# A change to a kernel

A Trainium2 kernel in Tile for eight cores. Each change is traced through the code before it is run; then its result is given, and at the end why.

## The inputs

From the reference program:

~~~python
kernel_name = 'mk_adaln_d1_jaxref_r4_376f7b'
~~~

The reference program's inputs, by name, type and shape, before any split over the cores:

~~~text
L0_attn_x: bfloat16 [1, 2048, 512]
L0_attn_Q_w: bfloat16 [16, 512, 128]
L0_attn_Q_b: bfloat16 [16, 128]
L0_attn_K_w: bfloat16 [16, 512, 128]
L0_attn_K_b: bfloat16 [16, 128]
L0_attn_V_w: bfloat16 [16, 512, 128]
L0_attn_V_b: bfloat16 [16, 128]
L0_attn_O_w: bfloat16 [16, 128, 512]
L0_attn_O_b: bfloat16 [512]
L0_ffn_Wr: bfloat16 [512, 64]
L0_ffn_router_bias: bfloat16 [64]
L0_ffn_Wg: bfloat16 [64, 512, 128]
L0_ffn_Wu: bfloat16 [64, 512, 128]
L0_ffn_Wd: bfloat16 [64, 128, 512]
L0_ffn_Sg: bfloat16 [2, 512, 512]
L0_ffn_Su: bfloat16 [2, 512, 512]
L0_ffn_Sd: bfloat16 [2, 512, 512]
L0_c: bfloat16 [1, 512]
L0_wmod: bfloat16 [512, 3072]
~~~

## The kernel

This version passes the check below.

~~~python
import math
import concourse.bass as bass
from concourse import mybir
from concourse.libnrt import PhysicalAddress
from concourse.replica_groups import get_dma_mask_from_physical, logical_to_physical_core_id
BF = mybir.dt.bfloat16
FH = mybir.dt.float16
F32 = mybir.dt.float32
I32 = mybir.dt.int32
I16 = mybir.dt.int16
AF = mybir.ActivationFunctionType
ALU = mybir.AluOpType
AX = mybir.AxisListType
G8 = [list(range(8))]
ALL = ("core_a", "core_b", "hbm")
def input_shard_spec():
    s = {}
    for n in ("Q", "K", "V"):
        s[f"L0_attn_{n}_w"] = (ALL, None, None)
        s[f"L0_attn_{n}_b"] = (ALL, None)
    for n in ("Wg", "Wu", "Wd"):
        s[f"L0_ffn_{n}"] = (ALL, None, None)
    return s
def kernel(tc, ins, outs):
    nc = tc.nc
    pid = nc.sync.partition_id()
    with tc.sbuf_pool(name="fl", bufs=1) as flp:
        flag = flp.tile([1, 1], I32, name="flag")
        body(tc, ins, outs, pid, flag, False)
        v = nc.values_load(flag[0:1, 0:1], min_val=0, max_val=1)
        with tc.If(v > 0):
            body(tc, ins, outs, pid, flag, True)
def body(tc, ins, outs, pid, flag, slow):
    nc = tc.nc
    V, S, P, T = nc.vector, nc.scalar, nc.gpsimd, nc.tensor
    out = outs[0]
    g = lambda n: ins["L0_" + n]
    x = g("attn_x")
    d_all = nc.dram_tensor("d_alls" if slow else "d_all", [2048, 512], FH)
    d_snd = nc.dram_tensor("d_snds" if slow else "d_snd", [2048, 512], BF)
    SC = 1.0 / math.sqrt(128.0)
    with tc.sbuf_pool(name="c", bufs=1) as c, tc.sbuf_pool(name="w", bufs=1 if slow else 2) as w, \
         tc.sbuf_pool(name="rg", bufs=1) as rg, tc.sbuf_pool(name="fw", bufs=3) as fw, tc.sbuf_pool(name="pp", bufs=1 if slow else 4) as pp, \
         tc.psum_pool(name="psS", bufs=3) as psS, tc.psum_pool(name="psO", bufs=2) as psO, tc.psum_pool(name="psM", bufs=3) as psM:
        def mm(shape=(128, 512), dt=F32):
            return psM.tile(list(shape), dt, name="mm", tag="mm")
        cT = c.tile([128, 4], BF, name="cT")
        nc.scalar.dma_start(out=cT[:], in_=g("c")[0].rearrange("(p k) -> p k", k=4))
        xc = [rg.tile([128, 4, 512], BF, name=f"xc{j}", offset=24576 + 4096 * j) for j in range(4)]
        xv = x[0].rearrange("(j t p) d -> j p t d", p=128, t=4)
        nc.sync.dma_start(out=xc[0][:, 0:2], in_=xv[0][:, 0:2])
        nc.sync.dma_start(out=xc[0][:, 2:4], in_=xv[0][:, 2:4])
        wm = [rg.tile([128, 4, 1024], BF, name="wma", offset=0), rg.tile([128, 4, 2048], BF, name="wmb", offset=8192)]
        wmv = g("wmod").rearrange("(p k) n -> p k n", k=4)
        nc.sync.dma_start(out=wm[0][:], in_=wmv[:, :, 0:1024])
        wq = rg.tile([128, 2, 4, 128], BF, name="wq", offset=82176)
        wk = rg.tile([128, 2, 4, 128], BF, name="wk", offset=84224)
        wv = rg.tile([128, 2, 4, 128], BF, name="wv", offset=86272)
        for wt, n in ((wq, "Q"), (wk, "K"), (wv, "V")):
            nc.sync.dma_start(out=wt[:], in_=g(f"attn_{n}_w").rearrange("h (p k) d -> p h k d", k=4))
        nc.sync.dma_start(out=xc[1][:], in_=xv[1])
        bc = c.tile([128, 3, 2], BF, name="bc")
        with nc.allow_non_contiguous_dma(reason="small"):
            for i, n in enumerate("QKV"):
                nc.scalar.dma_start(out=bc[:, i, :], in_=g(f"attn_{n}_b").rearrange("h d -> d h"))
        for j in range(2, 4):
            nc.sync.dma_start(out=xc[j][:], in_=xv[j])
        nc.sync.dma_start(out=wm[1][:], in_=wmv[:, :, 1024:3072])
        hs = c.tile([128, 2, 4, 256], BF, name="hs")
        xo = hs[:, 0].rearrange("p (a c) b -> p a (c b)", a=2)
        for j in range(4):
            nc.sync.dma_start(out=xo[(j % 2) * 64:(j % 2) * 64 + 64, j // 2, :],
                              in_=x[0][bass.ds(pid * 64 + 512 * j, 64), :])
        obc = c.tile([128, 4], BF, name="obc")
        nc.sync.dma_start(out=obc[:], in_=g("attn_O_b").rearrange("(p k) -> p k", k=4))
        rbb = c.tile([128, 64], BF, name="rbb")
        nc.sync.dma_start(out=rbb[:], in_=g("ffn_router_bias")[:].unsqueeze(0).to_broadcast([128, 64]))
        wr = c.tile([128, 4, 64], BF, name="wr")
        nc.sync.dma_start(out=wr[:], in_=g("ffn_Wr").rearrange("(p k) e -> p k e", k=4))
        ow = c.tile([128, 16, 512], BF, name="ow")
        nc.sync.dma_start(out=ow[:], in_=g("attn_O_w").rearrange("h d m -> d h m"))
        if not slow:
            zt = c.tile([128, 512], BF, name="zt")
            P.memset(zt[:], 0.0)
            nc.sync.dma_start(out=d_snd[:, :].rearrange("(t p) d -> p t d", p=128), in_=zt[:].unsqueeze(1).to_broadcast([128, 16, 512]))
        ident = c.tile([128, 128], BF, name="ident")
        ones = c.tile([128, 128], BF, name="ones")
        V.memset(ones[:], 1.0)
        identh = c.tile([128, 128], FH, name="identh")
        P.affine_select(out=ident[:], in_=ones[:], pattern=[[1, 128]], compare_op=ALU.is_equal, fill=0.0, base=0, channel_multiplier=-1)
        V.tensor_copy(identh[:], ident[:])
        T1 = c.tile([128, 128], BF, name="T1")
        P.affine_select(out=T1[:], in_=ones[:], pattern=[[1, 128]], compare_op=ALU.is_ge, fill=0.0, base=0, channel_multiplier=-1)
        P.memset(T1[0:64, 64:128], 0.0)
        T2 = c.tile([128, 128], BF, name="T2")
        P.memset(T2[:], 0.0)
        P.memset(T2[0:64, 0:64], 1.0)
        P.memset(T2[64:128, 64:128], 1.0)
        T3 = c.tile([128, 128], BF, name="T3")
        P.memset(T3[:], 0.0)
        P.memset(T3[0:64, 64:128], 1.0)
        i16_ = c.tile([128, 16], I32, name="i16_")
        P.iota(i16_[:], pattern=[[1, 16]], base=0, channel_multiplier=0)
        io64 = c.tile([128, 64], F32, name="io64")
        P.iota(io64[:], pattern=[[1, 64]], base=0, channel_multiplier=0, allow_small_or_imprecise_dtypes=True)
        iop = c.tile([128, 1], F32, name="iop")
        P.iota(iop[:], pattern=[[0, 1]], base=0, channel_multiplier=1, allow_small_or_imprecise_dtypes=True)
        if slow:
            io2k = c.tile([128, 2048], I16, name="io2k")
            P.iota(io2k[:], pattern=[[1, 2048]], base=0, channel_multiplier=0, allow_small_or_imprecise_dtypes=True)
        hib = c.tile([128, 2, 64], BF, name="hib")
        P.iota(hib[:].rearrange("p a (r e) -> p a r e", e=8), pattern=[[8, 2], [1, 8], [0, 8]], base=0, channel_multiplier=0, allow_small_or_imprecise_dtypes=True)
        I16_8 = c.tile([128, 16, 8], I16, name="I16_8")
        P.iota(I16_8[:], pattern=[[8, 16], [0, 8]], base=0, channel_multiplier=0)
        I8_64 = c.tile([128, 8, 64], I16, name="I8_64")
        P.iota(I8_64[:], pattern=[[1, 8], [0, 64]], base=0, channel_multiplier=0)
        pm = c.tile([128, 1], I32, name="pm")
        P.iota(pm[:], pattern=[[0, 1]], base=0, channel_multiplier=1)
        pm8 = c.tile([128, 1], I32, name="pm8")
        V.tensor_scalar(out=pm8[:], in0=pm[:], scalar1=7, scalar2=None, op0=ALU.bitwise_and)
        pd8 = c.tile([128, 1], I32, name="pd8")
        V.tensor_scalar(out=pd8[:], in0=pm[:], scalar1=3, scalar2=None, op0=ALU.arith_shift_right)
        Em = c.tile([128, 8, 128], BF, name="Em")
        P.memset(Em[:], 0.0)
        with nc.allow_low_precision(reason="zeros and ones"):
            for s2 in range(8):
                V.tensor_tensor(out=Em[:, s2, :].rearrange("p (a b) -> p a b", b=8)[:, :, s2], in0=i16_[:], in1=pd8[:].to_broadcast([128, 16]), op=ALU.is_equal)
        mk2 = c.tile([128, 8], F32, name="mk2")
        V.tensor_tensor(out=mk2[:], in0=i16_[:, 0:8], in1=pm8[:].to_broadcast([128, 8]), op=ALU.is_equal)
        mk1 = c.tile([128, 8], F32, name="mk1")
        V.tensor_copy(mk1[:], mk2[:])
        TT = c.tile([128, 2, 128], BF, name="TT")
        P.affine_select(out=TT[:, 0, :], in_=ones[:], pattern=[[1, 128]], compare_op=ALU.is_ge, fill=0.0, base=-1, channel_multiplier=-1)
        P.affine_select(out=TT[:, 1, :], in_=ones[:], pattern=[[1, 128]], compare_op=ALU.is_ge, fill=0.0, base=0, channel_multiplier=-1)
        nhalf = c.tile([128, 4], F32, name="nhalf")
        P.memset(nhalf[:], -0.5)
        none_ = c.tile([128, 1], F32, name="none_")
        P.memset(none_[:], -1.0)
        th = w.tile([128, 4], F32, name="th")
        S.activation(th[:], cT[:], AF.Tanh, scale=0.5)
        cs = c.tile([128, 4], F32, name="cs")
        V.tensor_scalar(out=cs[:], in0=th[:], scalar1=0.5, scalar2=0.5, op0=ALU.mult, op1=ALU.add)
        V.tensor_tensor(out=cs[:], in0=cs[:], in1=cT[:], op=ALU.mult)
        csh = c.tile([128, 4, 2], BF, name="csh")
        V.tensor_copy(csh[:, :, 0], cs[:])
        V.tensor_tensor(out=csh[:, :, 1], in0=cs[:], in1=csh[:, :, 0], op=ALU.subtract)
        def st4(ap):
            return ap.rearrange("q (p k) -> q p k", k=4)
        def modcol(vec, add1, name):
            r = c.tile([128, 4], F32, name=name)
            ps = mm((128, 4, 2))
            for dc in range(4):
                for k in range(4):
                    T.matmul(ps[:, dc, :], lhsT=st4(wm[vec > 1][:, k, vec % 2 * 512 if vec < 2 else vec * 512 - 1024:][:, 0:512])[:, :, dc],
                             rhs=csh[:, k, :], start=(k == 0), stop=(k == 3))
            t0 = w.tile([128, 4], F32, name="mct")
            V.tensor_scalar(out=t0[:], in0=ps[:, :, 0], scalar1=add1, scalar2=None, op0=ALU.add)
            V.tensor_tensor(out=r[:], in0=t0[:], in1=ps[:, :, 1], op=ALU.add)
            return r
        sa = modcol(0, 0.0, "sa")
        ca = modcol(1, 1.0, "ca")
        hT = rg.tile([128, 4, 2048], FH, name="hT", offset=40960)
        qT = rg.tile([128, 2, 2048], FH, name="qT", offset=57344)
        kT = rg.tile([128, 2, 2048], FH, name="kT", offset=65536)
        va = rg.tile([128, 16, 2, 130], FH, name="va", offset=73728)
        P.memset(va[:, :, :, 128:130], 1.0)
        bcf = c.tile([128, 3, 2], F32, name="bcf")
        qbf, kbf, vbf = bcf[:, 0], bcf[:, 1], bcf[:, 2]
        ri_all = c.tile([128, 32], F32, name="ri_all")
        def rstd_of(mv, n):
            ve = w.tile([128, 4], F32, name="ve")
            P.tensor_scalar(out=ve[:, 0:n], in0=mv[:, 0:n, 1], scalar1=1e-5, scalar2=None, op0=ALU.add)
            rs = w.tile([128, 4], F32, name="rs")
            P.tensor_tensor(out=rs[:, 0:n], in0=ve[:, 0:n], in1=nhalf[:, 0:n], op=ALU.pow)
            return rs
        def affine(dst, src, sc, bi, act):
            if act:
                S.activation(dst, src, AF.Identity, scale=sc, bias=bi)
            elif sc is None:
                V.tensor_scalar(out=dst, in0=src, scalar1=bi, scalar2=None, op0=ALU.add)
            else:
                V.tensor_scalar(out=dst, in0=src, scalar1=sc, scalar2=bi, op0=ALU.mult, op1=ALU.add)
        def ln1(j):
            st = w.tile([128, 4, 6], F32, name="st")
            mv = w.tile([128, 4, 2], F32, name="mv")
            for t in range(4):
                V.bn_stats(st[:, t, :], xc[j][:, t, :])
                V.bn_aggr(mv[:, t, :], st[:, t, :])
            if j == 0:
                rs2 = [rstd_of(mv[:, 0:2, :], 2), rstd_of(mv[:, 2:4, :], 2)]
                rs = [rs2[t // 2][:, t % 2:t % 2 + 1] for t in range(4)]
            else:
                rs4 = rstd_of(mv, 4)
                rs = [rs4[:, t:t + 1] for t in range(4)]
            xh = rg.tile([128, 4, 512], FH, name=f"xh{j}", offset=88320 + 4096 * (j % 2))
            for t in range(4):
                V.tensor_scalar(out=xh[:, t, :], in0=xc[j][:, t, :], scalar1=mv[:, t, 0:1], scalar2=rs[t],
                                op0=ALU.subtract, op1=ALU.mult)
            return xh
        def stage1(j, xh):
            js = slice(j * 512, j * 512 + 512)
            def tr(k):
                ps = mm((128, 512), FH)
                for t in range(4):
                    T.transpose(ps[:, t * 128:t * 128 + 128], st4(xh[:, t, :])[:, :, k], identh[:])
                affine(hT[:, k, js], ps[:], ca[:, k:k + 1], sa[:, k:k + 1], k % 2 == 0 if j < 3 else False)
            def qk(h, wt, bf, dst, act):
                ps = mm()
                for k in range(4):
                    T.matmul(ps[:], lhsT=wt[:, h, k, :], rhs=hT[:, k, js], start=(k == 0), stop=(k == 3))
                if act:
                    S.activation(dst[:, h, js], ps[:], AF.Identity, bias=bf[:, h:h + 1])
                else:
                    affine(dst[:, h, js], ps[:], None, bf[:, h:h + 1], False)
            def vu(t2):
                ps = mm()
                for t in (2 * t2, 2 * t2 + 1):
                    for k in range(4):
                        T.matmul(ps[:, (t % 2) * 256:(t % 2) * 256 + 256], lhsT=hT[:, k, j * 512 + t * 128: j * 512 + t * 128 + 128],
                                 rhs=wv[:, :, k, :], start=(k == 0), stop=(k == 3))
                dst = va[:, 4 * j + 2 * t2:4 * j + 2 * t2 + 2, :, 0:128]
                src = ps[:].rearrange("p (t h d) -> p t h d", t=2, h=2)
                if t2 == 0 and j < 2:
                    S.copy(dst, src)
                else:
                    V.tensor_copy(dst, src)
            u = [lambda k=k: tr(k) for k in range(4)]
            u += [lambda: qk(0, wq, qbf, qT, j < 2), lambda: qk(0, wk, kbf, kT, False), lambda: vu(0), lambda: vu(1),
                  lambda: qk(1, wq, qbf, qT, j < 2), lambda: qk(1, wk, kbf, kT, False)]
            return u
        snd = [c.tile([128, 8, 2, 2, 64], FH, name=f"snd{a}") for a in range(2)]
        def attn_out(j, h, On):
            ps = mm((128, 512), FH)
            for b in range(4):
                T.transpose(ps[:, b * 128:b * 128 + 128], On[b // 2][:, b % 2, :], identh[:])
            affine(snd[j // 2][:, :, h, j % 2, :], ps[:].rearrange("p (r i) -> p r i", r=8), None, vbf[:, h:h + 1], False)
        def evac_O(j, h, O, bb, On):
            c0 = (j * 2 + h) * 4 + 2 * bb
            V.reciprocal(ri_all[:, c0:c0 + 2], O[:, :, 128])
            for b in range(2):
                if b == 0:
                    S.activation(On[:, b, :], O[:, b, 0:128], AF.Copy, scale=ri_all[:, c0 + b:c0 + b + 1])
                else:
                    V.tensor_scalar(out=On[:, b, :], in0=O[:, b, 0:128], scalar1=ri_all[:, c0 + b:c0 + b + 1], scalar2=None, op0=ALU.mult)
        def attn(j, h):
            groups = [[(4 * j, 0, 0)], [(4 * j + 1, 128, 0), (4 * j + 3, 384, 384)], [(4 * j + 2, 256, 0)]]
            groups += [[(kb, 0, 0)] for kb in range(4 * j)]
            last = {b: len(groups) - 1 for b in range(2)}
            st = {"O": None, "seen": set()}
            def score(gr):
                tot = gr[-1][2] + 512 - gr[-1][1]
                Sp = psS.tile([128, 512], F32, name="Sp", tag="Sp")
                for kb, qs, off in gr:
                    T.matmul(Sp[:, off:off + 512 - qs], lhsT=kT[:, h, kb * 128:kb * 128 + 128],
                             rhs=qT[:, h, j * 512 + qs:j * 512 + 512], start=True, stop=True)
                Pt = pp.tile([128, 512], FH, name="Pt")
                S.activation(Pt[:, 0:tot], Sp[:, 0:tot], AF.Exp, scale=SC, bias=none_[:])
                for kb, qs, off in gr:
                    if kb >= 4 * j:
                        P.affine_select(out=Pt[:, off:off + 128], in_=Pt[:, off:off + 128], pattern=[[1, 128]],
                                        compare_op=ALU.is_ge, fill=0.0, base=0, channel_multiplier=-1)
                return Pt
            def value(gi, gr, Pt):
                if st["O"] is None:
                    st["O"] = [psO.tile([128, 2, 130], F32, name="O", tag="O") for _ in range(2)]
                O = st["O"]
                for kb, qs, off in gr:
                    for b in range(qs // 128, 4):
                        bb = b // 2
                        T.matmul(O[bb][:, b % 2, 0:129], lhsT=Pt[:, off + b * 128 - qs:off + b * 128 - qs + 128],
                                 rhs=va[:, kb, h, 0:129], start=bb not in st["seen"], stop=(gi == len(groups) - 1),
                                 skip_group_check=True)
                        st["seen"].add(bb)
            def fin_():
                On = [w.tile([128, 2, 128], FH, name=f"On{bb}", tag="On", bufs=4) for bb in range(2)]
                for bb in range(2):
                    evac_O(j, h, st["O"][bb], bb, On[bb])
                return On
            return groups, score, value, fin_
        def attn_all(j, fill):
            seq = []
            for h in range(2):
                groups, score, value, fin_ = attn(j, h)
                for gi, gr in enumerate(groups):
                    seq.append((h, gi, gr, score, value, fin_, gi == len(groups) - 1))
            AHEAD = 3
            Pts = {}
            pend = []
            nf = 0
            for i in range(len(seq) + AHEAD):
                if i < len(seq):
                    h, gi, gr, score, value, fin_, lst = seq[i]
                    Pts[i] = score(gr)
                if i >= AHEAD:
                    h, gi, gr, score, value, fin_, lst = seq[i - AHEAD]
                    value(gi, gr, Pts.pop(i - AHEAD))
                    if pend and i - AHEAD >= pend[0][2] + 3:
                        h0, On, _ = pend.pop(0)
                        attn_out(j, h0, On)
                    if lst:
                        pend.append((h, fin_(), i - AHEAD))
                want = (i + 1) * len(fill) // len(seq)
                while nf < min(want, len(fill)):
                    fill[nf]()
                    nf += 1
            for h0, On, _ in pend:
                attn_out(j, h0, On)
        def attn_slow(j, h):
            On = [w.tile([128, 2, 128], FH, name=f"On{bb}", tag="On", bufs=4) for bb in range(2)]
            for b in range(4):
                n = (4 * j + b + 1) * 128
                q0 = j * 512 + b * 128
                Ss = rg.tile([128, 2048], F32, name=f"Ss{j}{h}{b}", offset=88320)
                for o in range(0, n, 512):
                    m = min(512, n - o)
                    Sp = psS.tile([128, 512], F32, name="Sp", tag="Sp")
                    T.matmul(Sp[:, 0:m], lhsT=qT[:, h, q0:q0 + 128], rhs=kT[:, h, o:o + m], start=True, stop=True)
                    V.tensor_scalar(out=Ss[:, o:o + m], in0=Sp[:, 0:m], scalar1=SC, scalar2=None, op0=ALU.mult)
                P.affine_select(out=Ss[:, n - 128:n], in_=Ss[:, n - 128:n], pattern=[[-1, 128]], compare_op=ALU.is_ge,
                                fill=-100000.0, base=0, channel_multiplier=1)
                mx = w.tile([128, 1], F32, name="mx")
                V.tensor_reduce(out=mx[:], in_=Ss[:, 0:n], axis=AX.X, op=ALU.max)
                V.tensor_scalar(out=mx[:], in0=mx[:], scalar1=-1.0, scalar2=None, op0=ALU.mult)
                Pq = pp.tile([128, 2048], FH, name="Pq")
                S.activation(Pq[:, 0:n], Ss[:, 0:n], AF.Exp, bias=mx[:])
                O = psO.tile([128, 2, 130], F32, name="O", tag="O")
                for kb in range(n // 128):
                    ps = mm((128, 512), FH)
                    T.transpose(ps[:, 0:128], Pq[:, kb * 128:kb * 128 + 128], identh[:])
                    pT = w.tile([128, 128], FH, name="pT")
                    V.tensor_copy(pT[:], ps[:, 0:128])
                    T.matmul(O[:, 0, 0:129], lhsT=pT[:], rhs=va[:, kb, h, 0:129], start=(kb == 0), stop=(kb == n // 128 - 1))
                V.reciprocal(ri_all[:, b:b + 1], O[:, 0, 128:129])
                V.tensor_scalar(out=On[b // 2][:, b % 2, :], in0=O[:, 0, 0:128], scalar1=ri_all[:, b:b + 1], scalar2=None, op0=ALU.mult)
            attn_out(j, h, On)
        rows = c.tile([128, 5, 512], F32, name="rows")
        ga, gb, cbB, sbB = (rows[:, i, :] for i in range(4))
        rowd = nc.dram_tensor("rowds" if slow else "rowd", [5, 512], F32)
        def modrows():
            mc = c.tile([128, 5, 4], F32, name="mc")
            for i, vec in ((0, 2), (1, 5)):
                r = modcol(vec, 0.0, f"g{vec}")
                m1 = w.tile([128, 4], F32, name="m1")
                V.scalar_tensor_tensor(out=m1[:], in0=r[:], scalar=-1.0, in1=r[:], op0=ALU.mult, op1=ALU.max)
                V.tensor_scalar(out=m1[:], in0=m1[:], scalar1=0.25, scalar2=None, op0=ALU.max)
                m2 = w.tile([128, 4], F32, name="m2")
                V.tensor_scalar(out=m2[:], in0=r[:], scalar1=0.0, scalar2=2.0, op0=ALU.is_ge, op1=ALU.mult)
                V.scalar_tensor_tensor(out=mc[:, i, :], in0=m2[:], scalar=-1.0, in1=m1[:], op0=ALU.add, op1=ALU.mult)
            V.tensor_copy(mc[:, 2, :], modcol(4, 1.0, "cb")[:])
            V.tensor_copy(mc[:, 3, :], modcol(3, 0.0, "sb")[:])
            V.tensor_tensor(out=mc[:, 4, :], in0=mc[:, 0, :], in1=obc[:], op=ALU.mult)
            nc.sync.dma_start(out=rowd[:, :].rearrange("v (p k) -> p v k", k=4), in_=mc[:])
            nc.sync.dma_start(out=rows[:].rearrange("p v d -> p (v d)"), in_=rowd[:, :].flatten().unsqueeze(0).to_broadcast([128, 2560]))
        owf = ow[:].bitcast(FH)
        sdf, edf = [None], [None]
        def fold_o():
            for r in range(16):
                (V if r % 2 else P).tensor_tensor(out=owf[:, r, :], in0=ow[:, r, :], in1=ga, op=ALU.mult)
        def fold_s():
            sdf[0] = sd[:].bitcast(FH)
            for s_ in range(2):
                for hc in range(4):
                    V.tensor_tensor(out=sdf[0][:, s_, hc, :], in0=sd[:, s_, hc, :], in1=gb, op=ALU.mult)
        def fold_e():
            edf[0] = ed[:].bitcast(FH)
            for e in range(8):
                V.tensor_tensor(out=edf[0][:, e, :], in0=ed[:, e, :], in1=gb, op=ALU.mult)
        def xb_prep():
            for a in range(2):
                P.tensor_tensor(out=xb[:, a, :], in0=rows[:, 4, :], in1=xo[:, a, :], op=ALU.add)
            V.tensor_copy(rb[:], rbb[:])
        rc = [c.tile([128, 8, 2, 2, 64], FH, name=f"rc{a}") for a in range(2)]
        xb = c.tile([128, 2, 512], F32, name="xb")
        x2 = [c.tile([128, 512], F32, name=f"x2_{a}") for a in range(2)]
        n2 = [c.tile([128, 512], FH, name=f"n2_{a}") for a in range(2)]
        h2T = c.tile([128, 4, 256], FH, name="h2T")
        GS = [c.tile([128, 8, 8], F32, name=f"GS{a}") for a in range(2)]
        GR = [c.tile([128, 8, 8], F32, name=f"GR{a}") for a in range(2)]
        rb = c.tile([128, 64], F32, name="rb")
        lg = [c.tile([128, 68], F32, name=f"lg{a}") for a in range(2)]
        for a in range(2):
            P.memset(lg[a][:, 64:68], 1e30)
        rc8 = [c.tile([128, 8], BF, name=f"rc8_{a}") for a in range(2)]
        def exch(o, i, shared, pat, kind):
            with tc.collective(replica_groups=G8, shared_outs=[shared], sems=1) as cc:
                (r,) = cc.sems
                cc.remote_dma_broadcast_einops(o, i, remote_sem=r, **{kind: pat})
                cc.wait_inc(r, 16, acquire=[shared])
        def a2a(a):
            exch(rc[a][:].rearrange("p r h j i -> p r (h j i)"), snd[a][:].rearrange("p r h j i -> p r (h j i)"),
                 rc[a][:], "R p S f -> S p R f", "rearrange")
        def owner(a, mid=None):
            ps = mm()
            for r in range(8):
                for h in range(2):
                    T.matmul(ps[:], lhsT=rc[a][:, r, h].rearrange("p j i -> p (j i)"), rhs=(owf if a else ow)[:, 2 * r + h, :],
                             start=(r == 0 and h == 0), stop=(r == 7 and h == 1))
            if a:
                V.tensor_tensor(out=x2[a][:], in0=ps[:], in1=xb[:, a, :], op=ALU.add)
            else:
                V.tensor_tensor(out=x2[a][:], in0=ps[:], in1=ga, op=ALU.mult)
                V.tensor_tensor(out=x2[a][:], in0=x2[a][:], in1=xb[:, a, :], op=ALU.add)
            st = w.tile([128, 1, 6], F32, name="st2")
            mv = w.tile([128, 1, 2], F32, name="mv2")
            V.bn_stats(st[:, 0, :], x2[a][:])
            V.bn_aggr(mv[:, 0, :], st[:, 0, :])
            rs = rstd_of(mv, 1)
            t1 = fw.tile([128, 512], F32, name="t1", tag="f512")
            V.scalar_tensor_tensor(out=t1[:], in0=x2[a][:], scalar=mv[:, 0, 0:1], in1=cbB, op0=ALU.subtract, op1=ALU.mult)
            h2f = fw.tile([128, 512], F32, name="h2f", tag="f512")
            V.scalar_tensor_tensor(out=h2f[:], in0=t1[:], scalar=rs[:, 0:1], in1=sbB, op0=ALU.mult, op1=ALU.add)
            S.copy(n2[a][:], h2f[:])
            hl = w.tile([128, 512], FH, name="hl")
            V.tensor_tensor(out=hl[:], in0=h2f[:], in1=n2[a][:], op=ALU.subtract)
            if mid:
                mid()
            pth = mm((128, 512), FH)
            ptl = mm((128, 512), FH)
            for src, pt in ((n2[a], pth), (hl, ptl)):
                for k in range(4):
                    T.transpose(pt[:, k * 128:k * 128 + 128], st4(src[:])[:, :, k], identh[:])
            hh = h2T[:, :, a * 128:a * 128 + 128]
            S.copy(hh, pth[:].rearrange("p (k t) -> p k t", k=4))
            hl2 = w.tile([128, 4, 128], FH, name="hl2")
            V.tensor_copy(hl2[:], ptl[:].rearrange("p (k t) -> p k t", k=4))
            lp = mm((128, 64))
            for k in range(4):
                T.matmul(lp[:], lhsT=hh[:, k, :], rhs=wr[:, k, :], start=(k == 0), stop=False)
            for k in range(4):
                T.matmul(lp[:], lhsT=hl2[:, k, :], rhs=wr[:, k, :], start=False, stop=(k == 3))
            V.tensor_tensor(out=lg[a][:, 0:64], in0=lp[:], in1=rb[:], op=ALU.add)
            m8 = w.tile([128, 8], F32, name="m8")
            V.max(m8[:], lg[a][:, 0:64])
            m8b = w.tile([128, 8], F32, name="m8b")
            P.memset(m8b[:, 4:8], 1e30)
            V.tensor_copy(m8b[:, 0:4], m8[:, 0:4])
            rp = w.tile([128, 68], F32, name="rp")
            V.match_replace(rp[:], m8b[:], lg[a][:], -3e38)
            mk = w.tile([128, 64], F32, name="mk")
            V.tensor_scalar(out=mk[:], in0=rp[:, 0:64], scalar1=-3e38, scalar2=None, op0=ALU.is_equal)
            if not slow:
                with nc.allow_low_precision(reason="counts up to 4"):
                    V.tensor_reduce(out=rc8[a][:], in_=mk[:].rearrange("p (c e) -> p c e", e=8), axis=AX.X, op=ALU.add)
            nm = w.tile([128, 1], F32, name="nm")
            V.tensor_scalar(out=nm[:], in0=m8[:, 0:1], scalar1=-1.0, scalar2=None, op0=ALU.mult)
            ee = w.tile([128, 64], F32, name="ee")
            S.activation(ee[:], lg[a][:, 0:64], AF.Exp, bias=nm[:])
            e4 = w.tile([128, 4], F32, name="e4")
            den = w.tile([128, 1], F32, name="den")
            S.activation(e4[:], m8[:, 0:4], AF.Exp, bias=nm[:], accum_out=den[:])
            rd = w.tile([128, 1], F32, name="rd")
            V.reciprocal(rd[:], den[:])
            V.tensor_scalar(out=ee[:], in0=ee[:], scalar1=rd[:], scalar2=1e-30, op0=ALU.mult, op1=ALU.max)
            V.tensor_tensor(out=GS[a][:].rearrange("p r e -> p (r e)"), in0=ee[:], in1=mk[:], op=ALU.mult)
            dv = d_all[a * 1024:(a + 1) * 1024, :].rearrange("(r p) d -> p r d", p=128)
            with tc.collective(replica_groups=G8, shared_outs=[GR[a][:], d_all[a * 1024:(a + 1) * 1024, :]], sems=2) as cc:
                cc.remote_dma_broadcast_einops(GR[a][:], GS[a][:], remote_sem=cc.sems[0], rearrange="R p S e -> S p R e")
                cc.remote_dma_broadcast_einops(dv, n2[a][:], remote_sem=cc.sems[1], repeat="R p d -> S p R d")
                cc.wait_inc(cc.sems[0], 16, acquire=[GR[a][:]])
                cc.wait_inc(cc.sems[1], 16, acquire=[d_all[a * 1024:(a + 1) * 1024, :]])
        ps_s = {}
        A_ = [rg.tile([128, 8, 128], BF, name=f"A{a}", offset=82176 + 2048 * a) for a in range(2)]
        B_ = [rg.tile([128, 4, 8, 64], BF, name=f"B{a}", offset=86272 + 4096 * a) for a in range(2)]
        Ms = [c.tile([128, 8], BF, name=f"Ms{a}") for a in range(2)]
        def tables(a):
            M = w.tile([128, 8, 8], BF, name="M")
            V.tensor_scalar(out=M[:], in0=GR[a][:], scalar1=0.0, scalar2=None, op0=ALU.is_gt)
            pp_ = mm((128, 8, 8))
            T.matmul(pp_[:], lhsT=T1[:], rhs=M[:], start=True, stop=False)
            for r in range(8):
                T.matmul(pp_[:], lhsT=T3[:], rhs=M[:, r:r + 1, :].to_broadcast([128, 8, 8]), start=False, stop=(a == 0 and r == 7))
                if r < 7:
                    T.matmul(pp_[:, r + 1:8, :], lhsT=T2[:], rhs=M[:, r:r + 1, :].to_broadcast([128, 7 - r, 8]), start=False, stop=False)
            if a == 0:
                with nc.allow_low_precision(reason="small counts"):
                    V.tensor_reduce(out=Ms[0][:], in_=M[:].rearrange("p r e -> p e r"), axis=AX.X, op=ALU.add)
            else:
                T.matmul(pp_[:], lhsT=ones[:], rhs=Ms[0][:].unsqueeze(1).to_broadcast([128, 8, 8]), start=False, stop=True)
            pq_ = mm((128, 8, 8))
            for e in range(8):
                T.matmul(pq_[:], lhsT=TT[:, 0, :], rhs=M[:, :, e:e + 1].to_broadcast([128, 8, 8]), start=(e == 0), stop=(e == 7))
                if e < 7:
                    T.matmul(pq_[:, :, e + 1:8], lhsT=ident[:], rhs=M[:, :, e:e + 1].to_broadcast([128, 8, 7 - e]), start=False, stop=False)
            sf = w.tile([128, 64], F32, name="sf")
            V.tensor_tensor(out=sf[:].rearrange("p (r e) -> p r e", e=8), in0=pp_[:], in1=M[:], op=ALU.mult)
            pq = w.tile([128, 64], BF, name="pq")
            S.copy(pq[:].rearrange("p (r e) -> p r e", e=8), pq_[:])
            si = w.tile([128, 64], I16, name="si")
            V.tensor_scalar(out=si[:], in0=sf[:], scalar1=-1.0, scalar2=None, op0=ALU.add)
            lo = w.tile([128, 64], I16, name="lo")
            V.tensor_scalar(out=lo[:], in0=si[:], scalar1=7, scalar2=None, op0=ALU.bitwise_and)
            hi = w.tile([128, 64], I16, name="hi")
            V.tensor_tensor(out=hi[:], in0=si[:], in1=lo[:], op=ALU.subtract)
            gr = w.tile([128, 64], BF, name="gr")
            P.tensor_copy(gr[:], GR[a][:].rearrange("p r e -> p (r e)"))
            Bt = w.tile([128, 8, 64], BF, name="Bt")
            V.tensor_tensor(out=Bt[:], in0=lo[:].unsqueeze(1).to_broadcast([128, 8, 64]), in1=I8_64[:], op=ALU.is_equal)
            S.activation(B_[a][:, 1].rearrange("p s e -> p (s e)"), Bt[:].rearrange("p s e -> p (s e)"), AF.Copy, scale=iop[:])
            V.tensor_tensor(out=A_[a][:].rearrange("p r (s e) -> p r s e", e=8),
                            in0=hi[:].rearrange("p (r e) -> p r e", e=8).unsqueeze(2).to_broadcast([128, 8, 16, 8]),
                            in1=I16_8[:].unsqueeze(1).to_broadcast([128, 8, 16, 8]), op=ALU.is_equal)
            for v, t_ in ((0, hib[:, a, :]), (2, gr[:]), (3, pq[:])):
                V.tensor_tensor(out=B_[a][:, v], in0=Bt[:], in1=t_.unsqueeze(1).to_broadcast([128, 8, 64]), op=ALU.mult)
        X_ = []
        def xpart(a):
            if a == 0:
                X_.append(psS.tile([128, 4, 8, 8], F32, name="X", tag="Sp"))
            for r in range(8):
                T.matmul(X_[0][:], lhsT=A_[a][:, r, :], rhs=B_[a][:, :, :, r * 8:r * 8 + 8], start=(a == 0 and r == 0), stop=(a == 1 and r == 7))
        def xtable():
            Xm = w.tile([128, 4, 8, 8], BF, name="Xm")
            V.tensor_tensor(out=Xm[:], in0=X_[0][:], in1=mk1[:].unsqueeze(1).unsqueeze(1).to_broadcast([128, 4, 8, 8]), op=ALU.mult)
            Y = mm((128, 4, 8))
            for s2 in range(8):
                T.matmul(Y[:], lhsT=Em[:, s2, :], rhs=Xm[:, :, s2, :], start=(s2 == 0), stop=(s2 == 7))
            Z = c.tile([128, 4, 8], F32, name="Z")
            V.tensor_copy(Z[:], Y[:])
            rid = c.tile([128, 8], F32, name="rid")
            idx = c.tile([128, 8], I32, name="idx")
            V.scalar_tensor_tensor(out=idx[:], in0=Z[:, 0], scalar=128.0, in1=Z[:, 1], op0=ALU.mult, op1=ALU.add)
            if slow:
                V.tensor_copy(rid[:], idx[:])
            dst = c.tile([128, 8], I32, name="dst")
            if not slow:
                em_ = w.tile([128, 8], F32, name="em_")
                V.tensor_scalar(out=em_[:], in0=Z[:, 2], scalar1=0.0, scalar2=4096.0, op0=ALU.is_le, op1=ALU.mult)
                V.tensor_tensor(out=em_[:], in0=em_[:], in1=Z[:, 3], op=ALU.add)
                V.scalar_tensor_tensor(out=dst[:], in0=Z[:, 0], scalar=128.0, in1=em_[:], op0=ALU.mult, op1=ALU.add)
            return Z, rid, idx, dst
        tot = c.tile([128, 2, 8], F32, name="tot")
        Dm = [c.tile([128, 8, 128], BF, name=f"Dm{a}") for a in range(2)] if not slow else None
        def totals():
            for a in range(2):
                ps = mm((128, 8))
                T.matmul(ps[:], lhsT=ones[:], rhs=rc8[a][:], start=True, stop=True)
                V.tensor_copy(tot[:, a, :], ps[:])
        def dmat(a):
            for c2 in range(4):
                ps = mm((128, 2, 2, 128))
                for ci in range(2):
                    T.matmul(ps[:, ci].rearrange("p u t -> p (u t)"), lhsT=rc8[a][:, 2 * c2 + ci:2 * c2 + ci + 1].to_broadcast([128, 128]),
                             rhs=TT[:].rearrange("p u t -> p (u t)"), start=True, stop=True)
                se = w.tile([128, 2, 2, 128], FH, name="se")
                S.copy(se[:], ps[:])
                le = w.tile([128, 2, 128], FH, name="le")
                V.tensor_scalar(out=le[:], in0=se[:, :, 0, :], scalar1=iop[:], scalar2=None, op0=ALU.is_le)
                V.scalar_tensor_tensor(out=Dm[a][:, 2 * c2:2 * c2 + 2, :], in0=se[:, :, 1, :], scalar=iop[:], in1=le[:], op0=ALU.is_gt, op1=ALU.mult)
        def late_loads():
            for t_, n in ((sg, "Sg"), (su, "Su"), (sd, "Sd")):
                nc.sync.dma_start(out=t_[:], in_=g("ffn_" + n).rearrange("s (p k) h -> p s k h", k=4) if n != "Sd" else g("ffn_Sd").rearrange("s (k p) h -> p s k h", p=128))
            nc.sync.dma_start(out=eg[:], in_=g("ffn_Wg").rearrange("e (p k) h -> p e k h", k=4))
            nc.sync.dma_start(out=eu[:], in_=g("ffn_Wu").rearrange("e (p k) h -> p e k h", k=4))
            nc.sync.dma_start(out=ed[:], in_=g("ffn_Wd").rearrange("e p d -> p e d"))
        xh_ = ln1(0)
        P.tensor_copy(bcf[:], bc[:])
        for u in stage1(0, xh_):
            u()
        for j in range(4):
            fill = []
            if j < 3:
                xh_ = ln1(j + 1)
                fill = stage1(j + 1, xh_)
            if j == 1:
                fill += [modrows, xb_prep]
            if j == 3:
                sg = rg.tile([128, 2, 4, 512], BF, name="sg", offset=0)
                su = rg.tile([128, 2, 4, 512], BF, name="su", offset=8192)
                sd = rg.tile([128, 2, 4, 512], BF, name="sd", offset=16384)
                eg = rg.tile([128, 8, 4, 128], BF, name="eg", offset=24576)
                eu = rg.tile([128, 8, 4, 128], BF, name="eu", offset=32768)
                ed = rg.tile([128, 8, 512], BF, name="ed", offset=40960)
                late_loads()
                a2a(0)
                fill = [lambda: owner(0)] + [lambda: None] * 2 + [fold_o] + [lambda: None] + [fold_s]
            if slow:
                if j < 3:
                    for u in fill:
                        u()
                for h in range(2):
                    attn_slow(j, h)
                if j == 3:
                    for u in fill:
                        u()
            else:
                attn_all(j, fill)
        def silu_mul(gp, up, dst, n):
            tt = w.tile([128, 256], F32, name="tt")
            S.activation(tt[:, 0:n], gp, AF.Tanh, scale=0.5)
            t2 = w.tile([128, 256], F32, name="t2")
            V.scalar_tensor_tensor(out=t2[:, 0:n], in0=tt[:, 0:n], scalar=1.0, in1=gp, op0=ALU.add, op1=ALU.mult)
            V.scalar_tensor_tensor(out=dst, in0=t2[:, 0:n], scalar=0.5, in1=up, op0=ALU.mult, op1=ALU.mult)
        fin = xb
        def sh_up(a, s):
            for h2 in range(2):
                ps = mm((128, 2, 2, 128))
                for i, wt in ((0, sg), (1, su)):
                    for hi_ in range(2):
                        hc = 2 * h2 + hi_
                        for k in range(4):
                            T.matmul(ps[:, i, hi_, :], lhsT=wt[:, s, k, hc * 128:hc * 128 + 128], rhs=h2T[:, k, a * 128:a * 128 + 128],
                                     start=(k == 0), stop=(k == 3))
                silu_mul(ps[:, 0].rearrange("p c t -> p (c t)"), ps[:, 1].rearrange("p c t -> p (c t)"),
                         hs2[a][:, s, 2 * h2:2 * h2 + 2, :].rearrange("p c t -> p (c t)"), 256)
        def sh_down(a):
            ps = mm()
            for s in range(2):
                for hc in range(4):
                    T.matmul(ps[:], lhsT=hs2[a][:, s, hc, :], rhs=sdf[0][:, s, hc, :], start=(s == 0 and hc == 0), stop=(s == 1 and hc == 3))
            return ps
        def fin_add(a, ps):
            V.tensor_tensor(out=fin[:, a, :], in0=ps[:], in1=x2[a][:], op=ALU.add)
        hs2 = [c.tile([128, 2, 4, 128], BF, name=f"hs2_{a}") for a in range(2)]
        xgs = [None] * 8
        def gather(e):
            xgs[e] = w.tile([128, 512], FH, name="xg", bufs=1) if slow else rg.tile([128, 512], FH, name=f"xg{e}", offset=73728 + 1024 * e)
            P.indirect_dma_start(out=xgs[e][:], out_offset=None, in_=d_all[:], in_offset=bass.IndirectOffsetOnAxis(ap=idx[:, e:e + 1], axis=0))
        fold_e()
        a2a(1)
        tables(0)
        sh_up(0, 0)
        d0 = []
        def mid():
            sh_up(0, 1)
            d0.append(sh_down(0))
        owner(1, mid)
        xpart(0)
        fin_add(0, d0[0])
        sh_up(1, 0)
        tables(1)
        xpart(1)
        Z, rid, idx, dst = xtable()
        if not slow:
            for e in range(8):
                gather(e)
            totals()
        sh_up(1, 1)
        fin_add(1, sh_down(1))
        if not slow:
            ok = w.tile([128, 32], F32, name="ok")
            V.tensor_scalar(out=ok[:], in0=ri_all[:], scalar1=1.0 / 60000, scalar2=None, op0=ALU.is_ge)
            V.scalar_tensor_tensor(out=ok[:], in0=ri_all[:], scalar=1000.0, in1=ok[:], op0=ALU.is_le, op1=ALU.mult)
            okm = c.tile([128, 1], F32, name="okm")
            V.tensor_reduce(out=okm[:], in_=ok[:], axis=AX.X, op=ALU.min)
            okt = w.tile([128, 1], F32, name="okt")
            V.tensor_reduce(out=okt[:], in_=tot[:].rearrange("p a c -> p (a c)"), axis=AX.X, op=ALU.max)
            V.tensor_scalar(out=okt[:], in0=okt[:], scalar1=128.5, scalar2=None, op0=ALU.is_le)
            V.tensor_tensor(out=okm[:], in0=okm[:], in1=okt[:], op=ALU.mult)
            oka = c.tile([128, 8, 1], F32, name="oka")
        def set_flag():
            okb = c.tile([128, 1], BF, name="okb")
            with nc.allow_low_precision(reason="zeros and ones"):
                V.tensor_reduce(out=okb[:], in_=oka[:].rearrange("p r d -> p (r d)"), axis=AX.X, op=ALU.min)
            fps = mm((128, 1))
            T.matmul(fps[0:1, 0:1], lhsT=okb[:], rhs=ones[:, 0:1], start=True, stop=True)
            V.tensor_scalar(out=flag[:], in0=fps[0:1, 0:1], scalar1=127.5, scalar2=None, op0=ALU.is_lt)
        yy = c.tile([128, 8, 512], BF, name="yy") if slow else rg.tile([128, 8, 512], BF, name="yy", offset=65536)
        if slow:
            DT = rg.tile([128, 8, 2048], BF, name="DT", offset=49152)
        prev = []
        xts, hes = {}, {}
        def ex_load(e):
            pt = mm((128, 512), FH)
            for k in range(4):
                T.transpose(pt[:, k * 128:k * 128 + 128], st4(xgs[e][:])[:, :, k], identh[:])
            xts[e] = w.tile([128, 4, 128], FH, name="xt", bufs=1 if slow else 4)
            if e % 2:
                V.tensor_copy(xts[e][:], pt[:].rearrange("p (k t) -> p k t", k=4))
            else:
                S.copy(xts[e][:], pt[:].rearrange("p (k t) -> p k t", k=4))
        def ex_gu(es):
            gu = psS.tile([128, 2, 2, 128], F32, name="gu", tag="Sp")
            for q, e in enumerate(es):
                for i, wt in ((0, eg), (1, eu)):
                    for k in range(4):
                        T.matmul(gu[:, i, q, :], lhsT=wt[:, e, k, :], rhs=xts[e][:, k, :], start=(k == 0), stop=(k == 3))
            he = w.tile([128, 2, 128], BF, name="he")
            n = len(es) * 128
            silu_mul(gu[:, 0].rearrange("p q t -> p (q t)")[:, 0:n], gu[:, 1].rearrange("p q t -> p (q t)")[:, 0:n],
                     he[:].rearrange("p q t -> p (q t)")[:, 0:n], n)
            for q, e in enumerate(es):
                hes[e] = he[:, q, :]
        def ex_y(e):
            yp = psO.tile([128, 512], F32, name="yp", tag="O")
            T.matmul(yp[:], lhsT=hes[e], rhs=edf[0][:, e, :], start=True, stop=True)
            if e % 2:
                V.tensor_scalar(out=yy[:, e, :], in0=yp[:], scalar1=Z[:, 2, e:e + 1], scalar2=None, op0=ALU.mult)
            else:
                S.activation(yy[:, e, :], yp[:], AF.Identity, scale=Z[:, 2, e:e + 1])
            if not slow:
                i_ = P.indirect_dma_start(out=d_snd[:], out_offset=bass.IndirectOffsetOnAxis(ap=dst[:, e:e + 1], axis=0), in_=yy[:, e, :],
                                          in_offset=None, bounds_check=2047, oob_is_err=False).ins
                for p_ in prev:
                    tc.declare_no_dep(i_, p_, reason="rows of different experts are distinct")
                prev.append(i_)
        if slow:
            for e in range(8):
                gather(e)
                V.tensor_scalar(out=DT[:, e, :], in0=io2k[:], scalar1=rid[:, e:e + 1], scalar2=None, op0=ALU.is_equal)
                ex_load(e)
                ex_gu([e])
                ex_y(e)
        else:
            for e in range(4):
                ex_load(e)
            ex_gu([0, 1])
            for p2 in range(4):
                if p2 < 3:
                    ex_gu([2 * p2 + 2, 2 * p2 + 3])
                ex_y(2 * p2)
                ex_y(2 * p2 + 1)
                if p2 < 2:
                    ex_load(2 * p2 + 4)
                    ex_load(2 * p2 + 5)
            dmat(0)
            dmat(1)
        og = [rg.tile([128, 512], BF, name=f"og{a}", offset=16384 + 1024 * a) for a in range(2)]
        ev = [rg.tile([128, 8, 512] if slow else [128, 2, 8, 256], BF, name=f"ev{a}", offset=8192 * a) for a in range(2)]
        ov = out[0].rearrange("(j r i) d -> j i r d", j=4, r=8)
        if slow:
            part = [rg.tile([128, 8, 512], BF, name=f"part{a}", offset=24576 + 8192 * a) for a in range(2)]
            red = [c.tile([128, 512], BF, name=f"red{a}") for a in range(2)]
        else:
            rcv = [rg.tile([128, 8, 512], BF, name=f"rcv{a}", offset=49152 + 8192 * a) for a in range(2)]
            Q4 = [(a, q) for a in range(2) for q in range(2)]
            with tc.collective(replica_groups=G8, shared_outs=[rcv[0][:], rcv[1][:], oka[:]], sems=5) as cc:
                for i, (a, q) in enumerate(Q4):
                    cc.remote_dma_broadcast_einops(rcv[a][:, :, q * 256:q * 256 + 256], d_snd[a * 1024:(a + 1) * 1024, q * 256:q * 256 + 256],
                                                   remote_sem=cc.sems[i], rearrange="R (S q) d -> S q R d")
                cc.remote_dma_broadcast_einops(oka[:], okm[:], remote_sem=cc.sems[4], repeat="R p d -> S p R d")
                for i, (a, q) in enumerate(Q4):
                    cc.wait_inc(cc.sems[i], 16, acquire=[rcv[a][:, :, q * 256:q * 256 + 256]])
                cc.wait_inc(cc.sems[4], 16, acquire=[oka[:]])
            for a, q in Q4:
                ps = mm((128, 256))
                for r in range(8):
                    T.matmul(ps[:], lhsT=Dm[a][:, r, :], rhs=rcv[a][:, r, q * 256:q * 256 + 256], start=(r == 0), stop=(r == 7))
                V.tensor_tensor(out=og[a][:, q * 256:q * 256 + 256], in0=ps[:], in1=fin[:, a, q * 256:q * 256 + 256], op=ALU.add)
            set_flag()
            for a in range(2):
                P.memset(ev[a][:], 0.0)
            with tc.collective(replica_groups=G8, shared_outs=[ev[0][:], ev[1][:]], sems=4) as cc:
                for arm in tc.SwitchCoreId([mybir.EngineType.Pool]):
                    r = arm.logical % 8
                    first = arm.logical - r
                    to = logical_to_physical_core_id(first, arm.node_id_4)
                    pa = PhysicalAddress.from_phys(to, node_id=arm.node_id_4)
                    if r:
                        mask = get_dma_mask_from_physical(int(arm) % 128, to)
                        for i, (a, q) in enumerate(Q4):
                            cc.remote_dma(ev[a][:, q, r, :], og[a][:, q * 256:q * 256 + 256], remote_sem=cc.sems[i],
                                          pid=pa.pnc, routing_id=pa.rid, dma_engine_mask=mask)
                    else:
                        cc.wait_entry_barrier(synchronizes=[ev[0][:], ev[1][:]])
                        n = sum(bin(get_dma_mask_from_physical(logical_to_physical_core_id(first + k, arm.node_id_4), to)).count("1")
                                for k in range(1, 8))
                        for i, (a, q) in enumerate(Q4):
                            cc.wait_inc(cc.sems[i], n, acquire=[ev[a][:, q]])
            for a, q in Q4:
                for jj in range(2):
                    js = slice(jj * 64, jj * 64 + 64)
                    nc.sync.dma_start(out=ov[2 * a + jj][:, 0, q * 256:q * 256 + 256], in_=og[a][js, q * 256:q * 256 + 256])
                    nc.sync.dma_start(out=ov[2 * a + jj][:, 1:8, q * 256:q * 256 + 256], in_=ev[a][js, q, 1:8, :])
        for a in range(2 if slow else 0):
            for r in range(8):
                ps = mm()
                for e in range(8):
                    T.matmul(ps[:], lhsT=DT[:, e, a * 1024 + r * 128:a * 1024 + r * 128 + 128], rhs=yy[:, e, :], start=(e == 0), stop=(e == 7))
                V.tensor_copy(part[a][:, r, :], ps[:])
            with tc.collective(replica_groups=G8, shared_outs=[red[a][:]], shared_ins=[part[a][:]], sems=1) as cc:
                (rr,) = cc.sems
                cc.remote_dma_broadcast_einops(red[a][:], part[a][:], remote_sem=rr, reduce="R p S d -> S p d", op=ALU.add)
                cc.wait_inc(rr, 64, acquire=[red[a][:]], acquire_for_writing=[part[a][:]])
            V.tensor_tensor(out=og[a][:], in0=red[a][:], in1=fin[:, a, :], op=ALU.add)
            exch(ev[a][:], og[a][:], ev[a][:], "R p d -> S p R d", "repeat")
            for jj in range(2):
                nc.sync.dma_start(out=ov[2 * a + jj], in_=ev[a][jj * 64:jj * 64 + 64, :, :])
~~~

## The check

Each version is built for the chip and then run in the instruction-level simulator with its race detector on. The run must end, and the outputs must be finite and agree with the reference within bounds. A version can fail by a data race, a semaphore race, a deadlock, NaN or inf, wrong values, a read of memory that it has not written, or a refusal by the build. The simulator fills memory that was never written with NaN and refuses most reads of bytes that still belong to an earlier tile. Tile gives a tile its slot at its first write; tiles of one tag take their slots in the order in which the code first writes them, while other ready work may be reordered; a deadlock over slots is found when the kernel is built. The race detector takes semaphore waits and drains, with what follows from them, as order. Queue order serves between TensorE's matmuls and transposes, except in the row-tile case below; on another engine it does not order a compute instruction's write after an earlier compute instruction's read, whatever the distance. It also counts as data races, when nothing orders them, two engines on one PSUM bank and 32-partition quadrant, reads included; two matmuls from different row tiles of one tiling mode into one bank and quadrant; and two Pool instructions in which different Q7 cores both read or both write the same 16 partitions, the cores being counted from each operand's start partition. A wait on an engine's compute instruction covers its earlier compute instructions. Most reads of SBUF or PSUM bytes last written under another tensor's name are refused, padding included.

## Change 1, to the kernel above

~~~diff
--- before.py
+++ after.py
@@ -714,7 +714,10 @@
             dmat(0)
             dmat(1)
         og = [rg.tile([128, 512], BF, name=f"og{a}", offset=16384 + 1024 * a) for a in range(2)]
-        ev = [rg.tile([128, 8, 512] if slow else [128, 2, 8, 256], BF, name=f"ev{a}", offset=8192 * a) for a in range(2)]
+        if slow:
+            ev = [rg.tile([128, 8, 512], BF, name=f"ev{a}", offset=8192 * a) for a in range(2)]
+        else:
+            ev = [t_[:].rearrange("p s k h -> p (s k h)").rearrange("p (q r d) -> p q r d", q=2, r=8) for t_ in (sg, su)]
         ov = out[0].rearrange("(j r i) d -> j i r d", j=4, r=8)
         if slow:
             part = [rg.tile([128, 8, 512], BF, name=f"part{a}", offset=24576 + 8192 * a) for a in range(2)]
@@ -736,9 +739,7 @@
                     T.matmul(ps[:], lhsT=Dm[a][:, r, :], rhs=rcv[a][:, r, q * 256:q * 256 + 256], start=(r == 0), stop=(r == 7))
                 V.tensor_tensor(out=og[a][:, q * 256:q * 256 + 256], in0=ps[:], in1=fin[:, a, q * 256:q * 256 + 256], op=ALU.add)
             set_flag()
-            for a in range(2):
-                P.memset(ev[a][:], 0.0)
-            with tc.collective(replica_groups=G8, shared_outs=[ev[0][:], ev[1][:]], sems=4) as cc:
+            with tc.collective(replica_groups=G8, shared_outs=ev, sems=4) as cc:
                 for arm in tc.SwitchCoreId([mybir.EngineType.Pool]):
                     r = arm.logical % 8
                     first = arm.logical - r
@@ -750,7 +751,7 @@
                             cc.remote_dma(ev[a][:, q, r, :], og[a][:, q * 256:q * 256 + 256], remote_sem=cc.sems[i],
                                           pid=pa.pnc, routing_id=pa.rid, dma_engine_mask=mask)
                     else:
-                        cc.wait_entry_barrier(synchronizes=[ev[0][:], ev[1][:]])
+                        cc.wait_entry_barrier(synchronizes=ev)
                         n = sum(bin(get_dma_mask_from_physical(logical_to_physical_core_id(first + k, arm.node_id_4), to)).count("1")
                                 for k in range(1, 8))
                         for i, (a, q) in enumerate(Q4):
~~~

### Trace

1. Hunks in order.
 - Hunk 1: fast-path `ev[a]` stops being an `rg` tile at offset 8192·a and becomes a [128, 2, 8, 256] view of `sg` (a=0) or `su` (a=1). The slow path keeps its [128, 8, 512] tiles.
 - Hunk 2: both `P.memset(ev[a][:], 0.0)` go, and `shared_outs` becomes the list `ev`.
 - Hunk 3: `synchronizes` takes the same list.

2. Shape. `sg` and `su` are [128, 2, 4, 512] BF, so 4096 elements or 8192 bytes per partition. `p s k h -> p (s k h)` merges contiguous dims. `(q r d)` with q=2, r=8 gives d=256, and 2·8·256 = 4096. `ev[1][:, 1, 7, :]` covers elements 3840 to 4095, the end of the row. Dim 0 remains the partition step. The last forms used are `ev[a][:, q, r, :]`, `ev[a][:, q]` and `ev[a][js, q, 1:8, :]`. They index an AP, as `xo[(j % 2) * 64:..., j // 2, :]` does. Dropping `[:]` is consistent, since the elements are already APs. In the slow path `ev[a][:]` still indexes a tile.

3. Space and overlap. `sg` occupies 0 to 8191 and `su` 8192 to 16383, exactly the bytes the old `ev` had. Does a later tile take those bytes while the view is live? `og` starts at 16384 (in `sd`), `rcv` at 49152 and 57344, `yy` at 65536, `xg` at 73728. The older `wma` (0 to 8191) and `wmb` (8192 to 24575) precede `sg`. Nothing fast-path intervenes. The slow body opens its own pools after these end. The two tiles simply live longer, and no new slot wait is formed.

4. Who writes the bytes before the first read? On core 0 (r = 0), the seven senders write `ev[a][:, q, r, :]` for r = 1..7. `cc.wait_inc(cc.sems[i], n, acquire=[ev[a][:, q]])` covers each of the four (a, q). The output DMA reads `1:8` only, so slot 0, still holding weights, is never read. For q=0, slot 0 is elements 0 to 255; the read starts at 256.

5. On cores 1 to 7 nobody writes `ev`, yet `nc.sync.dma_start(out=ov[2 * a + jj][:, 1:8, ...], in_=ev[a][js, q, 1:8, :])` runs. Formerly the memset supplied zeros. Now the bytes come from `late_loads`, which fills all of `sg` and `su` under those same names. They are written, finite weights, so neither a NaN fill nor a foreign-name read arises.

6. Do those weights make wrong values? Cores 1 to 7 now output weights where zeros stood. In the passing version core 5 already wrote its own `og` at slot 0 and zeros at the rest, which is not the result. A comparison of those cores, or a sum over cores, would already have failed, since core 5's rows land in core 0's positions. Only core 0's output can be what is compared, and there all eight slots are right.

7. Removed memset: which waits go with it? It ordered Pool after the last PE readers of `sg`/`su`. The last are in `sh_up(1, 1)`: `lhsT=wt[:, s, k, ...]`. Could a sender write core 0's `sg` while its PE still loads weights? The collective names these same tiles in `shared_outs`, so its entry has a write-after-read dependency on those matmuls, now within one tensor rather than through a tile release. Core 0 still has `cc.wait_entry_barrier(synchronizes=ev)`. The code that makes senders wait is inside the builder, but the declared tensor carries the dependency. `rcv` and `rc` are likewise declared with no preceding memset.

8. Further ordering. The load DMAs that wrote `sg`/`su` were waited on by PE before the matmuls, so waiting on PE covers that write-after-write. No cast alters those tiles: `fold_s` bitcasts `sd` and `fold_e` bitcasts `ed`; neither touches `sg` or `su`. Could data dependence also help? Core 0's own `og` needs `fin[:, 1]`, from `sh_down(1)`, which consumes `hs2[1]`, filled by `sh_up(1, 1)`. So core 0's PE readers are long finished on the local chain, but remote cores rely on the barrier.

9. Semaphores: four, with thresholds n unchanged. Pool neighbours: with the memsets gone, the gathers, the `d_snd` scatters and the `rcv` collective are followed directly by the `ev` collective, and that uses other buffers. Remote addresses: `sg` and `su` have fixed offsets in the same program on every core, so each sender's view names the same bytes at core 0.

10. Weighing. No fault was found. The riskiest new access is the remote write into core 0's `sg`/`su` behind their matmul readers, closed by `shared_outs=ev` with the entry barrier. The second is the read of stale weights on cores 1 to 7, harmless because slot positions there were never the result. The forecast is a pass, with some doubt over how the builder treats a rearranged view of a loaded tile as a shared output.

Verdict before the run: it passes the check (chance of passing: 83 in 100).

### Result

The version passed the check.

## Why change 1 passed

A near version read memory that it had not written, or went out of bounds:

~~~text
concourse.bass_interp.WorkerFailure: Worker process crashed during simulation: 2 (exit code 1), 3 (exit code 1), 4 (exit code 1), 5 (exit code 1), 6 (exit code 1), 7 (exit code 1), 8 (exit code 1)
Worker 2 raised RuntimeError: Attempt to read data for sbuf tensor ev0_2371 (id: 339) accessed memory that's potentially conflicting with
- sg_1216 (line 566, id: 175)
(The other workers' errors are in this exception's `raised`, and on stderr.)
~~~

From that version to this one:

~~~diff
--- before.py
+++ after.py
@@ -715,5 +715,8 @@
             dmat(1)
         og = [rg.tile([128, 512], BF, name=f"og{a}", offset=16384 + 1024 * a) for a in range(2)]
-        ev = [rg.tile([128, 8, 512] if slow else [128, 2, 8, 256], BF, name=f"ev{a}", offset=8192 * a) for a in range(2)]
+        if slow:
+            ev = [rg.tile([128, 8, 512], BF, name=f"ev{a}", offset=8192 * a) for a in range(2)]
+        else:
+            ev = [t_[:].rearrange("p s k h -> p (s k h)").rearrange("p (q r d) -> p q r d", q=2, r=8) for t_ in (sg, su)]
         ov = out[0].rearrange("(j r i) d -> j i r d", j=4, r=8)
         if slow:
@@ -737,5 +740,5 @@
                 V.tensor_tensor(out=og[a][:, q * 256:q * 256 + 256], in0=ps[:], in1=fin[:, a, q * 256:q * 256 + 256], op=ALU.add)
             set_flag()
-            with tc.collective(replica_groups=G8, shared_outs=[ev[0][:], ev[1][:]], sems=4) as cc:
+            with tc.collective(replica_groups=G8, shared_outs=ev, sems=4) as cc:
                 for arm in tc.SwitchCoreId([mybir.EngineType.Pool]):
                     r = arm.logical % 8
@@ -749,5 +752,5 @@
                                           pid=pa.pnc, routing_id=pa.rid, dma_engine_mask=mask)
                     else:
-                        cc.wait_entry_barrier(synchronizes=[ev[0][:], ev[1][:]])
+                        cc.wait_entry_barrier(synchronizes=ev)
                         n = sum(bin(get_dma_mask_from_physical(logical_to_physical_core_id(first + k, arm.node_id_4), to)).count("1")
                                 for k in range(1, 8))
~~~

The place most likely to break is the output DMA `in_=ev[a][js, q, 1:8, :]` on the seven cores whose switch arm only sends. Once `P.memset(ev[a][:], 0.0)` is gone, nothing after `late_loads` writes those bytes there. The near version kept a fresh `rg.tile` at `offset=8192 * a`, so those bytes had last been written under the name `sg`, and its run stopped with `Attempt to read data for sbuf tensor ev0_2371` conflicting with `sg_1216`. The workers named are 2 to 8. Worker 1 is not among them; it is likely logical core 0, which receives rows 1 to 7.

The line that prevents this is `for t_ in (sg, su)`: `ev` is now an access pattern on the same tensors that `late_loads` filled through `nc.sync.dma_start(out=t_[:], ...)`. Each is 2·4·512 = 4096 bf16 elements per partition, equal to 2·8·256, so every byte read was written under that name. The deciding rule is the checker's, from the check text and the message: most reads of bytes last written under another tensor's name are refused.

Cores 1 to 7 therefore output finite weights where zeros stood. The run passed, so these values did not fail the comparison. Core 0 reads only the slots its seven peers fill, behind `acquire=[ev[a][:, q]]`.

The trace in hindsight. The forecast was right. Step 5 decided it: the bytes read on the sending cores are loaded weights under their own names. The counts in steps 2 and 3 (4096 elements, 8192 bytes, offsets 0 and 8192) recount correctly. Step 6 inferred from the passing kernel's zeros that only core 0's result is compared; the comparison code is not printed, and the pass supports the inference. Step 7 rested on unprinted builder code for how `shared_outs=ev` holds the senders until core 0's matmuls have read `sg` and `su`; the pass settles that doubt, and the one on rearranged views in step 10, for the simulator only. The same code on a chip was not run.

To carry over. When a fill is removed from a buffer that some cores read without receiving into it, check on each such core who last wrote those bytes and under which tensor name; a view of the loaded tile and a new tile at the same offset differ in exactly that.
